# A change to a kernel

A Trainium2 kernel in raw Bass. Each change is traced through the code before it is run; then its result is given, and at the end why.

## The kernel

This version passes the check below. Parts that the changes do not touch are left out, as marked.

~~~python
from contextlib import ExitStack
import concourse.bass as bass
# ... lines 3 to 8 stand in the diff
ACT = mybir.ActivationFunctionType
AX_X = mybir.AxisListType.X
P = 128
EPS = 1e-5
MASKED = -1e10
TOP_K = 2
ROW = 2
def flamingo_gated_layer(nc, x, ctx_in, mask, g_xattn, g_ffn, Wq, bq, Wk, bk, Wv, bv, Wfc, bfc,
                         gate_kernel, w0, w1, wo, out):
    B, S, D = x.shape
    K2 = ctx_in.shape[1]
    HD = 16
    H = D // HD
    QT = S // P
    NT = B * QT
    DC = D // P
    E, _, F = w0.shape
    FC = F // P
    scale = float(HD) ** -0.5
# ... lines 28 to 35 left out
    HK = H * K2
    CH = -(-HK // P)
    first_head = [min(P * c // K2, H - 3) for c in range(CH)]
    VW = HD + 1
    T_GROUPS = [(0, 4), (4, 8), (8, CH)]
    REGION = NT + 1
    MOE_T = NT * TOP_K + E
    SPARE = MOE_T - NT * TOP_K + 1
    RW = D + ROW
    routed = nc.dram_tensor("routed_rows", [(E * REGION + SPARE) * P, RW], F32, kind="Internal").ap()
# ... lines 46 to 68 stand in the diff
        masked = sb("masked", [P, B * K2], BF16)
        own_i = sb("own_i", [P, HC], I32)
# ... lines 71 to 76 stand in the diff
        head_of = sb("head_of", [P, CH, 3])
        token_id = sb("token_id", [P, NT])
        token_i = sb("token_i", [P, NT], I32)
        expert_i = sb("expert_i", [P, 2, E], I32)
# ... lines 81 to 83 left out
        pad_rows = sb("pad_rows", [P, RW])
        pad_i = sb("pad_i", [P, 1], I32)
        xb = sb("xb", [P, 2, QT, D])
        xg = sb("xg", [P, 2, QT, D])
# ... lines 88 to 94 stand in the diff
        mrow = sb("mrow", [P, 2, K2], BF16)
        vbd = sb("vbd", [P, 2, CH, 3, VW])
        prob = sb("prob", [P, 2, CH * P])
        probT = sb("probT", [P, CH, P])
        mx = sb("mx", [P, 2, H])
        rden = sb("rden", [P, H])
        on = sb("on", [P, D])
# ... lines 102 to 136 left out
        tile_i = sb("tile_i", [P, MOE_T], I32)
        tile_f = sb("tile_f", [P, MOE_T])
        past = sb("past", [P, MOE_T, E])
# ... lines 140 to 157 stand in the diff
        psG = ps("psG", [P, 512])
# ... lines 159 to 164 stand in the diff
        wT_ps, wT_sb, tanh_done, valid_done = sem("wT_ps"), sem("wT_sb"), sem("tanh_done"), sem("valid_done")
        stat1, mvar1, eps1, rstd1, xn_done = sem("stat1"), sem("mvar1"), sem("eps1"), sem("rstd1"), sem("xn_done")
# ... lines 167 to 172 stand in the diff
        stat2, mvar2, eps2, rstd2, xn2_done = sem("stat2"), sem("mvar2"), sem("eps2"), sem("rstd2"), sem("xn2_done")
        n2T_ps, n2T_sb, g_ps, r_ps = sem("n2T_ps"), sem("n2T_sb"), sem("g_ps"), sem("r_ps")
        l_cp, l_max, l_idx, l_idf, l_oh, l_any, gap_done = (
            sem(n) for n in ("l_cp", "l_max", "l_idx", "l_idf", "l_oh", "l_any", "gap_done"))
        egap_done, w_sum, w_rec, w_one, w_done = (sem(n) for n in ("egap_done", "w_sum", "w_rec", "w_one", "w_done"))
        pos_done, base_done, pick_done, slotf_done, slot_done = (
            sem(n) for n in ("pos_done", "base_done", "pick_done", "slotf_done", "slot_done"))
# ... lines 180 to 188 stand in the diff
        LOOPS = B // UNR
        PEELED = 2
        def batches(eng, body):
            for b in range(PEELED * UNR):
                body(b, b % UNR, b // UNR)
            with eng.Fori(PEELED, LOOPS - 1) as it:
# ... lines 195 to 198 left out
        def tiles(eng, body, n=MOE_T, unroll=4):
            for u in range(unroll):
                body(u, u, 0)
            with eng.Fori(1, n // unroll - 1) as it:
                for u in range(unroll):
                    body(it * unroll + u, u, it)
            for u in range(unroll):
                body(n - unroll + u, u, n // unroll - 1)
        def known(v, least):
            return not isinstance(v, int) or v >= least
        def below(v, end):
            return not isinstance(v, int) or v < end
        def after(eng, *waits):
            for done, v in waits:
                eng.wait_ge(done, v)
            if waits:
                eng.sem_inc(passed[eng.engine], 1)
        block = ctx.enter_context(nc.Block())
        @block.sync
        def _(sp):
            def load_batch(b, u):
                sp.dma_start(xb[:, u], x_t[b] if isinstance(b, int) else x_t[bass.ds(b, 1)].rearrange("o p t d -> p (o t) d")).then_inc(x_in[u], 16)
                sp.dma_start(cb[:, u], ctx_in[b] if isinstance(b, int) else ctx_in[bass.ds(b, 1)].rearrange("o k d -> k (o d)")).then_inc(ctx_in_s[u], 16)
            sp.dma_start(xb[:, 0], x_t[0]).then_inc(x_in[0], 16)
            sp.dma_start(cb[:, 0], ctx_in[0]).then_inc(ctx_in_s[0], 16)
            for n, w in enumerate((Wk, Wq, Wv, Wfc)):
                sp.dma_start(raw[:, n], w.rearrange("(c p) d -> p c d", p=P)).then_inc(raw_in, 16)
            load_batch(1, 1)
            sp.dma_start(mask_sb, mask.rearrange("b k -> (b k)").rearrange("(o n) -> o n", o=1).to_broadcast([P, B * K2])).then_inc(mask_in, 16)
# ... lines 228 to 237 stand in the diff
                sp.dma_start(dst, x1[:, slot_]).then_inc(x1_out[slot_], 16)
            def batch(b, u, n):
                if known(b, 1):
                    store_x1(b * QT - 1, 1)
                if below(b, B - 2):
                    after(sp, (xn_done, b + 1))
                    after(sp, (xg_done, QT * (b + 1)))
# ... lines 245 to 250 stand in the diff
            for done in scattered:
                sp.wait_ge(done, 32 * NT // 4)
            for e in range(E):
                r = sp.value_load(base_i[0:1, e:e + 1], min_val=e * REGION * P, max_val=e * REGION * P + NT * P)
                sp.dma_start(routed[bass.ds(r, P), :], pad_rows[:]).then_inc(pad_out, 16)
            for s in range(SPARE):
                t0 = (E * REGION + s) * P
                sp.dma_start(routed[t0:t0 + P, :], pad_rows[:]).then_inc(pad_out, 16)
# ... lines 259 to 270 stand in the diff
            gp.dma_start(gates[:, 1:2], gf.to_broadcast([P, 1])).then_inc(gates_in, 16)
            gp.dma_start(bfc_rows[:], bfc.rearrange("(o d) -> o d", o=1).to_broadcast([P, D])).then_inc(const_in, 16)
            with nc.allow_non_contiguous_dma(reason="biases, one word a partition"):
                for n, v in enumerate((bq, bk, bv)):
                    for a in range(DC):
                        gp.dma_start(bias[:, n, a:a + 1], v[a * P:(a + 1) * P].rearrange("(q o) -> q o", o=1)).then_inc(const_in, 16)
            gp.iota(head_i[:], [[P, CH], [-K2, H]], base=0, channel_multiplier=1).then_inc(iota_done, 1)
            gp.iota(own_i[:], [[-HD, HC]], base=0, channel_multiplier=1).then_inc(iota_done, 1)
            gp.iota(token_i[:], [[P, NT]], base=0, channel_multiplier=1).then_inc(iota_done, 1)
            gp.iota(expert_i[:], [[0, 2], [1, E]], base=0, channel_multiplier=0).then_inc(iota_done, 1)
            gp.iota(tile_i[:], [[1, MOE_T]], base=0, channel_multiplier=0).then_inc(iota_done, 1)
            gp.iota(pad_i[:], [[0, 1]], base=NT * P, channel_multiplier=1).then_inc(iota_done, 1)
            gp.memset(ident[:], 0.0).then_inc(iota_done, 1)
            gp.memset(upper[:], 1.0).then_inc(iota_done, 1)
            gp.wait_ge(iota_done, N_IOTA)
            gp.affine_select(out=ident[:], in_=ident[:], compare_op=ALU.not_equal, fill=1.0, base=0,
                             pattern=[[-1, P]], channel_multiplier=1).then_inc(ident_done, 1)
            gp.affine_select(out=upper[:], in_=upper[:], compare_op=ALU.is_gt, fill=0.0, base=0,
                             pattern=[[1, P]], channel_multiplier=-1).then_inc(ident_done, 1)
            def rstd_1(b):
                after(gp, (mvar1, QT * (b + 1)))
                gp.tensor_scalar(ve1[:], mv1[:, :, 1], EPS, 1.0, ALU.add, ALU.mult).then_inc(eps1, 1)
                gp.wait_ge(eps1, b + 1)
                gp.tensor_tensor(rs1[:], ve1[:], half_neg[:], ALU.pow).then_inc(rstd1, 1)
            def spread_keys(b, u):
                after(gp, *([(s_ps, QT * (b - 1))] if known(b, 2) else []))
                gp.tensor_copy(mrow[0:1, u], masked[0:1, bass.ds(b * K2, K2)]).then_inc(mrow_done, 1)
                gp.wait_ge(k_sb, DC * (b + 1))
                for c in range(DC):
                    gp.tensor_tensor(kbd[:, u, c], kT[:, c].rearrange("p (o k) -> p o k", o=1).to_broadcast([P, HC, K2]),
                                     own[:].rearrange("p (h o) -> p h o", o=1).to_broadcast([P, HC, K2]), ALU.mult).then_inc(kbd_done, 1)
            def residual(b, u, n):
# ... lines 303 to 305 left out
                for t in range(QT):
                    gp.tensor_tensor(xg[:, u, t], xb[:, u, t], bfc_rows[:], ALU.add).then_inc(xg_done, 1)
# ... lines 308 to 313 left out
            def rstd_2(i):
                after(gp, (mvar2, i + 1))
                gp.tensor_scalar(ve2[:], mv2[:, 1:2], EPS, 1.0, ALU.add, ALU.mult).then_inc(eps2, 1)
                gp.wait_ge(eps2, i + 1)
                gp.tensor_tensor(rs2[:], ve2[:], half_neg[:, 0:1], ALU.pow).then_inc(rstd2, 1)
            def number_rows(i, u4):
                after(gp, (xn2_done, i + 1))
                gp.tensor_copy(rows[:, u4, :, D], token_id[:, bass.ds(i, 1)].to_broadcast([P, TOP_K])).then_inc(row_id, 1)
            def scatter(i, u4):
                after(gp, (slot_done, i + 1), (w_done, i + 1), (row_copy, i + 1), (row_id, i + 1))
                for k in range(TOP_K):
                    gp.indirect_dma_start(out=routed, out_offset=bass.IndirectOffsetOnAxis(ap=slot[:, u4, k:k + 1], axis=0),
                                          in_=rows[:, u4, k, :], in_offset=None).then_inc(scattered[u4], 16)
            def batch(b, u, n):
                for t in range(QT):
                    i = b * QT + t
                    u4 = u * QT + t
# ... lines 331 to 338 left out
                    if known(i, 3):
                        scatter(i - 3, (u4 - 3) % 4)
                    if t == 1 and below(b, B - 2):
                        spread_keys(b + 2, u)
            batches(gp, batch)
            rstd_2(NT - 1)
# ... lines 345 to 357 stand in the diff
        def _(act):
            act.wait_ge(gates_in, 32)
            act.activation(tanhg[:], gates[:], ACT.Tanh).then_inc(tanh_done, 1)
            for n, name in enumerate(("wk", "wq", "wv", "wfc")):
                act.wait_ge(wT_ps, n + 1)
                act.copy(wT[name][:].rearrange("p c d -> p (c d)"), banks4[:, n]).then_inc(wT_sb, 1)
            act.wait_ge(const_in, 16 * CONST_LOADS)
            def ctx_evac(b):
# ... lines 366 to 374 stand in the diff
            def q_evac(b, u):
                act.wait_ge(q_ps, b + 1)
                for a in range(DC):
                    act.activation(qT[:, u, a], psA[:, a * S:(a + 1) * S], ACT.Identity, bias=bias[:, 0, a:a + 1]).then_inc(q_sb, 1)
            def t_evac(i, g):
# ... lines 380 to 383 left out
                act.copy(probT[:, c0:c1].rearrange("p c q -> p (c q)"), psT[:, 0:(c1 - c0) * P]).then_inc(t_sb, 1)
            def exp_scores(i, t):
                act.wait_ge(s_sub, 2 * (i + 1))
                act.activation(prob[:, t, 0:HK], prob[:, t, 0:HK], ACT.Exp, scale=scale).then_inc(p_done, 1)
            def n2_evac(i):
                act.wait_ge(n2T_ps, i + 1)
                act.copy(xn2T[:].rearrange("p c q -> p (c q)"), psG[:, 0:D]).then_inc(n2T_sb, 1)
            def exp_gap(i):
                act.wait_ge(gap_done, i + 1)
                act.activation(egap[:], gap[:], ACT.Exp).then_inc(egap_done, 1)
            def o_evac(i):
# ... lines 395 to 406 stand in the diff
                for t in range(QT):
                    i = b * QT + t
                    u4 = u * QT + t
                    if known(i, 1):
                        o_evac(i - 1)
                    t_evac(i, 0)
# ... lines 413 to 420 stand in the diff
                    if t == 0 and below(b, B - 1):
                        q_evac(b + 1, 1 - u)
                    if t == 1 and below(b, B - 2):
                        ctx_evac(b + 2)
                    if t == 0 or below(b, B - 1):
# ... lines 426 to 431 stand in the diff
            exp_gap(NT - 2)
            copy_row(NT - 1, 3)
            n2_evac(NT - 1)
# ... lines 435 to 459 stand in the diff
            dve.memset(pad_rows[:, 0:D], 0.0).then_inc(dv_const, 1)
            dve.memset(pad_rows[:, D + 1:D + 2], 0.0).then_inc(valid_done, 1)
            dve.memset(half_neg[:], -0.5).then_inc(valid_done, 1)
            dve.memset(ones[:], 1.0).then_inc(valid_done, 1)
            dve.memset(one_e[:], 1.0).then_inc(valid_done, 1)
            dve.wait_ge(iota_done, N_IOTA)
            dve.tensor_copy(pad_rows[:, D:D + 1], pad_i[:]).then_inc(valid_done, 1)
            dve.tensor_copy(token_id[:], token_i[:]).then_inc(valid_done, 1)
            dve.tensor_copy(expert_f[:], expert_i[:]).then_inc(valid_done, 1)
            dve.tensor_copy(tile_f[:], tile_i[:]).then_inc(valid_done, 1)
            dve.tensor_copy(head_f[:], head_i[:]).then_inc(valid_done, 1)
            dve.tensor_copy(own_f[:], own_i[:]).then_inc(valid_done, 1)
            dve.wait_ge(valid_done, 10)
            dve.tensor_scalar(head_lt[:], head_f[:], K2 - 0.5, None, ALU.is_lt).then_inc(valid_done, 1)
            dve.tensor_scalar(own_lt[:], own_f[:], HD - 0.5, None, ALU.is_lt).then_inc(valid_done, 1)
            dve.tensor_scalar(region0[:], expert_f[:, 0], float(REGION * P), None, ALU.mult).then_inc(valid_done, 1)
            dve.tensor_scalar(base[:], expert_f[:, 0], float(REGION * P), None, ALU.mult).then_inc(valid_done, 1)
            dve.wait_ge(valid_done, 14)
            dve.scalar_tensor_tensor(out=own[:], in0=own_f[:], scalar=-0.5, in1=own_lt[:], op0=ALU.is_gt, op1=ALU.mult).then_inc(valid_done, 1)
            dve.scalar_tensor_tensor(out=head_f[:], in0=head_f[:], scalar=-0.5, in1=head_lt[:], op0=ALU.is_gt, op1=ALU.mult).then_inc(valid_done, 1)
            dve.wait_ge(valid_done, 16)
            for c in range(CH):
                dve.tensor_copy(head_of[:, c], head_f[:, c, first_head[c]:first_head[c] + 3]).then_inc(valid_done, 1)
            dve.wait_ge(valid_done, 16 + CH)
            for u in range(2):
                dve.tensor_copy(vbd[:, u, :, :, HD], head_of[:]).then_inc(valid_done, 1)
            dve.wait_ge(mask_in, 16)
            dve.tensor_scalar(valid[:], mask_sb, 0, None, ALU.not_equal).then_inc(valid_done, 1)
            dve.tensor_scalar(masked[:], mask_sb, 0, MASKED / scale, ALU.is_equal, ALU.mult).then_inc(valid_done, 1)
            dve.wait_ge(const_in, 16 * CONST_LOADS)
            dve.wait_ge(tanh_done, 1)
# ... lines 491 to 497 stand in the diff
                if known(b, 1):
                    dve.wait_ge(rstd1, b)
                for t in range(QT):
                    dve.bn_stats(st1[:, t], xb[:, u, t]).then_inc(stat1, 1)
                after(dve, (stat1, QT * (b + 1)))
                for t in range(QT):
                    dve.bn_aggr(mv1[:, t], st1[:, t]).then_inc(mvar1, 1)
            def norm_1(b, u):
# ... lines 506 to 509 left out
                for t in range(QT):
                    m = dve.tensor_scalar(xn[:, t], xb[:, u, t], mv1[:, t, 0:1], rs1[:, t:t + 1], ALU.subtract, ALU.mult)
                m.then_inc(xn_done, 1)
            def k_evac(b):
                dve.wait_ge(k_ps, b + 1)
                if known(b, 1):
                    dve.wait_ge(kbd_done, DC * b)
# ... lines 517 to 522 stand in the diff
                                  psA[:, 0:CH * 3 * HD].rearrange("p (n d) -> p n d", d=HD),
                                  head_of[:].rearrange("p c (h o) -> p (c h) o", o=1).to_broadcast([P, CH * 3, HD]), ALU.mult).then_inc(v_sb, 1)
            def softmax_shift(i, t):
# ... lines 526 to 532 left out
                for sv, h0, n, k in parts:
                    dve.tensor_tensor(prob[:, t, h0 * K2:(h0 + n * k) * K2].rearrange("p (n h k) -> p n h k", n=n, k=K2), sv,
                                      mx[:, t, h0:h0 + n * k].rearrange("p (n h o) -> p n h o", n=n, o=1).to_broadcast([P, n, k, K2]),
                                      ALU.subtract).then_inc(s_sub, 1)
            def o_norm(i):
                dve.wait_ge(o_ps, i + 1)
                ov = psB[:, 0:H * VW].rearrange("p (h d) -> p h d", d=VW)
                dve.reciprocal(rden[:], ov[:, :, HD]).then_inc(o_rec, 1)
                dve.wait_ge(o_rec, i + 1)
                dve.tensor_tensor(on[:].rearrange("p (h d) -> p h d", d=HD), ov[:, :, 0:HD],
                                  rden[:].rearrange("p (h o) -> p h o", o=1).to_broadcast([P, H, HD]), ALU.mult).then_inc(o_sb, 1)
            def residual_1(i, u, t, b):
# ... lines 545 to 548 left out
                dve.scalar_tensor_tensor(out=x1[:, t], in0=psB[:, 0:D], scalar=tanhg[:, 0:1], in1=xg[:, u, t], op0=ALU.mult, op1=ALU.add).then_inc(x1_done, 1)
# ... lines 550 to 553 left out
            def norm_2(i, t, u4, n):
                dve.wait_ge(rstd2, i + 1)
                dve.wait_ge(mvar2, i + 1)
                if known(n, 1):
                    dve.wait_ge(scattered[u4], 32 * n)
                dve.tensor_scalar(rows[:, u4, 0, 0:D], x1[:, t], mv2[:, 0:1], rs2[:, 0:1], ALU.subtract, ALU.mult).then_inc(xn2_done, 1)
            def choose(i):
                dve.wait_ge(g_ps, i + 1)
                dve.tensor_copy(logit[:], psG[:, D:D + E]).then_inc(l_cp, 1)
# ... lines 563 to 568 left out
                dve.tensor_tensor(gap[:], top[:, 1:2], top[:, 0:1], ALU.subtract).then_inc(gap_done, 1)
# ... lines 570 to 572 left out
                dve.tensor_tensor(chosen[:], expert_f[:], topf[:].rearrange("p (k o) -> p k o", o=1).to_broadcast([P, TOP_K, E]), ALU.is_equal).then_inc(l_oh, 1)
                dve.wait_ge(l_oh, i + 1)
                dve.tensor_tensor(chosen_any[:], chosen[:, 0], chosen[:, 1], ALU.add).then_inc(l_any, 1)
            def place(i, u4):
                dve.wait_ge(r_ps, i + 1)
                dve.tensor_tensor(pos[:], psG[:, D + E:D + 2 * E], base[:], ALU.add).then_inc(pos_done, 1)
                dve.wait_ge(egap_done, i + 1)
                dve.tensor_scalar(wsum[:], egap[:], 1.0, None, ALU.add).then_inc(w_sum, 1)
                dve.wait_ge(pos_done, i + 1)
                dve.tensor_tensor(base[:], psG[:, D + 2 * E:D + 3 * E], base[:], ALU.add).then_inc(base_done, 1)
                dve.tensor_tensor(picked[:], chosen[:], pos[:].rearrange("p (o e) -> p o e", o=1).to_broadcast([P, TOP_K, E]), ALU.mult).then_inc(pick_done, 1)
# ... lines 584 to 586 left out
                dve.tensor_reduce(slotf[:], picked[:], AX_X, ALU.add).then_inc(slotf_done, 1)
                dve.wait_ge(w_rec, i + 1)
                dve.tensor_tensor(rows[:, u4, 0, D + 1:D + 2], wrec[:], tanhg[:, 1:2], ALU.mult).then_inc(w_one, 1)
                dve.wait_ge(slotf_done, i + 1)
                dve.tensor_copy(slot[:, u4], slotf[:]).then_inc(slot_done, 1)
# ... lines 592 to 602 stand in the diff
            def batch(b, u, n):
                for t in range(QT):
                    i = b * QT + t
                    u4 = u * QT + t
                    if t == 0 or below(b, B - 1):
                        softmax_shift(i + 1, 1 - t)
                    if known(i, 1):
                        residual_1(i - 1, u if t else 1 - u, 1 - t, b if t else b - 1)
# ... lines 611 to 627 stand in the diff
            norm_2(NT - 1, 1, 3, LOOPS - 1)
            place(NT - 2, 2)
            choose(NT - 1)
            place(NT - 1, 3)
            steps = [0]
            def step(m):
                m.then_inc(tab, 1)
                steps[0] += 1
                dve.wait_ge(tab, steps[0])
# ... lines 637 to 649 left out
            step(dve.tensor_tensor(past[:], past[:], skip[:].rearrange("p (o e) -> p o e", o=1).to_broadcast([P, MOE_T, E]), ALU.mult))
            step(dve.tensor_reduce(tblk[:], past[:], AX_X, ALU.add))
            step(dve.tensor_tensor(tblk[:], tblk[:], tile_f[:], ALU.add))
            step(dve.tensor_copy(tblk_i[:], tblk[:]))
            dve.engine_nop().then_inc(tab_done, 1)
# ... lines 655 to 678 stand in the diff
            pe.wait_ge(raw_in, 16 * 4)
            for n in range(4):
                for c in range(DC):
                    for o in range(DC):
                        m = pe.transpose(banks4[:, n, (c * DC + o) * P:(c * DC + o + 1) * P], raw[:, n, o, c * P:(c + 1) * P], ident[:])
                m.then_inc(wT_ps, 1)
            def ctx_T(b, u, n):
                pe.wait_ge(ctx_in_s[u], 16 * (n + 1))
                if known(b, 1):
                    pe.wait_ge(k_sb, DC * b)
                for c in range(DC):
# ... lines 690 to 699 stand in the diff
                if known(b, 1):
                    pe.wait_ge(v_sb, b)
                for c in range(DC):
                    for t in range(QT):
                        m = pe.transpose(psA[:, c * S + t * P:c * S + (t + 1) * P], xn[:, t, c * P:(c + 1) * P], ident[:])
                m.then_inc(xT_ps, 1)
            def queries(b):
                pe.wait_ge(xT_sb, b + 1)
                for a in range(2):
# ... lines 709 to 726 stand in the diff
                pe.wait_ge(mrow_done, b + 1)
                if known(i, 1):
                    pe.wait_ge(s_sub, 2 * i)
                for n, h, k in S_BANKS:
                    pe.matmul(psS[:, n, 0:k * K2], ones[0:1, :], mrow[0:1, u].rearrange("p (o k) -> p o k", o=1).to_broadcast([1, k, K2]),
# ... lines 732 to 779 left out
            def rank(i):
                pe.wait_ge(l_any, i + 1)
                pe.matmul(psG[:, D + E:D + 2 * E], upper[:], chosen_any[:], start=True, stop=True)
                pe.matmul(psG[:, D + 2 * E:D + 3 * E], ones[:], chosen_any[:], start=True, stop=True).then_inc(r_ps, 1)
            pe.wait_ge(wT_sb, 4)
            pe.wait_ge(dv_const, 2)
            pe.wait_ge(gate_in, 16)
            ctx_T(0, 0, 0)
# ... lines 788 to 795 stand in the diff
            scores(1, 0, 1, 0)
            def batch(b, u, n):
                more = below(b, B - 1)
                for t in range(QT):
                    i = b * QT + t
                    u4 = u * QT + t
# ... lines 802 to 804 left out
                    if known(i, 2):
                        n2_T(i - 2, (u4 - 2) % 4)
                    if known(i, 1):
# ... lines 808 to 819 stand in the diff
                    if known(i, 2):
                        rank(i - 2)
                    if t == 1 and below(b, B - 2):
# ... lines 823 to 829 left out
            gate(NT - 2)
            rank(NT - 2)
# ... lines 832 to 880 stand in the diff
            g_T(MOE_T - 1, 3)
            down(MOE_T - 1, 3, expert_of(MOE_T - 1))
# ... lines 883 to 886 left out
def kernel(**inputs):
# ... lines 888 to 897 left out
    B, S, D = inputs["x"].shape
# ... lines 899 to 902 left out
~~~

## The check

Each version is built for the chip and then run in the instruction-level simulator with its race detector on. The run must end, and the outputs must be finite and agree with the reference within bounds. A version can fail by a data race, a semaphore race, a deadlock, NaN or inf, wrong values, a read of memory that it has not written, or a refusal by the build. The simulator fills memory that was never written with NaN and refuses most reads of bytes that still belong to an earlier tile. The race detector takes semaphore waits and drains, with what follows from them, as order. Queue order serves between TensorE's matmuls and transposes, except in the row-tile case below; on another engine it does not order a compute instruction's write after an earlier compute instruction's read, whatever the distance. It also counts as data races, when nothing orders them, two engines on one PSUM bank and 32-partition quadrant, reads included; two matmuls from different row tiles of one tiling mode into one bank and quadrant; and two Pool instructions in which different Q7 cores both read or both write the same 16 partitions, the cores being counted from each operand's start partition. A wait on an engine's compute instruction covers its earlier compute instructions. Most reads of SBUF or PSUM bytes last written under another tensor's name are refused, padding included.

## Change 1, to the kernel above

~~~diff
--- before.py
+++ after.py
@@ -3,6 +3,7 @@
 from concourse import mybir
 F32 = mybir.dt.float32
 BF16 = mybir.dt.bfloat16
+F32R = mybir.dt.float32r
 I32 = mybir.dt.int32
 U32 = mybir.dt.uint32
 ALU = mybir.AluOpType
@@ -46,23 +47,38 @@
     x_t = x.rearrange("b (t p) d -> b p t d", p=P)
     gx = g_xattn.rearrange("(o a) -> o a", o=1)
     gf = g_ffn.rearrange("(o a) -> o a", o=1)
-    with ExitStack() as ctx:
+    NQ = E * DC
+    QW = 2 * F + FC // DC * D
+    FR = QW // F
+    assert FR == 3 and FC // DC * D == F and NQ == B // 2
+    EARLY = 2 * DC
+    split_w = nc.dram_tensor("split_weights", [NQ, P, 2 * QW], F32, kind="Internal").ap()
+    with ExitStack() as ctx, ExitStack() as attention:
+        memory = ctx
         def sb(name, shape, dt=F32):
-            return ctx.enter_context(nc.sbuf_tensor(name, shape, dt))
+            return memory.enter_context(nc.sbuf_tensor(name, shape, dt))
         def ps(name, shape, dt=F32):
             return ctx.enter_context(nc.psum_tensor(name, shape, dt))
         def sem(name):
             return ctx.enter_context(nc.semaphore(name))
-        w0_sb = sb("w0_sb", [P, E, DC, F])
-        w1_sb = sb("w1_sb", [P, E, DC, F])
-        wo_sb = sb("wo_sb", [P, E, FC, D])
+        ident = sb("ident", [P, P])
+        texp_i = sb("texp_i", [P, MOE_T], I32)
+        tblk_i = sb("tblk_i", [P, MOE_T], I32)
+        et = sb("et", [P, 4, RW])
+        hs = sb("hs", [P, F])
+        eid = sb("eid", [P, 4], I32)
+        etT = sb("etT", [P, 2, 2, DC, P], F32R)
+        hgT = sb("hgT", [P, 2, FC, P], F32R)
+        memory = attention
+        sb("early_weights", [P, EARLY * 2 * QW])
+        w_raw = sb("w_raw", [P, FR, F])
+        w_part = sb("w_part", [P, 2, FR, F], F32R)
         wT = {n: sb(f"{n}T", [P, DC, D]) for n in ("wq", "wk", "wv", "wfc")}
         gate_sb = sb("gate_sb", [P, DC, E])
         bias = sb("bias", [P, 3, DC])
         bfc_rows = sb("bfc_rows", [P, D])
         gates = sb("gates", [P, 2])
         tanhg = sb("tanhg", [P, 2])
-        ident = sb("ident", [P, P])
         upper = sb("upper", [P, P], BF16)
         ones = sb("ones", [P, P], BF16)
         valid = sb("valid", [P, B * K2], BF16)
@@ -71,6 +87,7 @@
         own_f = sb("own_f", [P, HC])
         own_lt = sb("own_lt", [P, HC])
         own = sb("own", [P, HC])
+        pick_key = sb("pick_key", [K2, 3 * K2], BF16)
         head_i = sb("head_i", [P, CH, H], I32)
         head_f = sb("head_f", [P, CH, H])
         head_lt = sb("head_lt", [P, CH, H])
@@ -88,7 +105,9 @@
         cb = sb("cb", [K2, 2, D])
         xn = sb("xn", [P, QT, D])
         xnT = sb("xnT", [P, DC, S])
-        ctxT = sb("ctxT", [P, DC, 3, K2])
+        ctxT = sb("ctxT", [P, DC, K2])
+        vparts = sb("vparts", [K2, 3, D], BF16)
+        vrest = sb("vrest", [K2, D])
         qT = sb("qT", [P, 2, 2, S])
         kT = sb("kT", [P, DC, K2])
         kbd = sb("kbd", [P, 2, DC, HC, K2])
@@ -140,18 +159,11 @@
         texp = sb("texp", [P, MOE_T])
         texp2 = sb("texp2", [P, MOE_T])
         tblk = sb("tblk", [P, MOE_T])
-        texp_i = sb("texp_i", [P, MOE_T], I32)
-        tblk_i = sb("tblk_i", [P, MOE_T], I32)
+        raw = sb("raw", [P, 4, DC, D])
         mask_sb = prob[:].rearrange("p t n -> p (t n)").bitcast(I32)[:, 0:B * K2]
-        et = sb("et", [P, 4, RW])
-        hbuf = sb("hbuf", [P, 4, F])
-        hs, hg = hbuf[:, 0:2], hbuf[:, 2:4]
-        raw = hbuf[:].rearrange("p n (c d) -> p n c d", c=DC)
-        kbd_flat = kbd[:].rearrange("p u c h k -> p (u c h k)")
-        hgT = kbd_flat[:, 0:2 * F].rearrange("p (u c q) -> p u c q", u=2, c=FC)
-        etT = kbd_flat[:, 2 * F:2 * F + 2 * D].rearrange("p (u c q) -> p u c q", u=2, c=DC)
-        ey = sb("ey", [P, 2, D])
-        eid = sb("eid", [P, 4], I32)
+        attention.close()
+        memory = ctx
+        w_all = sb("w_all", [P, NQ, 2, FR, F], F32R)
         banks4 = ps("banks4", [P, 4, 512])
         psS, psK = banks4[:, 0:3], banks4[:, 3]
         psT = ps("psT", [P, 512])
@@ -159,6 +171,7 @@
         psA = ps("psA", [P, 512])
         psB = ps("psB", [P, 512])
         raw_in, const_in, mask_in, gates_in = sem("raw_in"), sem("const_in"), sem("mask_in"), sem("gates_in")
+        raw_w, w_lo, w_hi, split_out, w_in = sem("raw_w"), sem("w_lo"), sem("w_hi"), sem("split_out"), sem("w_in")
         gate_in, moe_in, x_in, ctx_in_s = sem("gate_in"), sem("moe_in"), [sem("x_in0"), sem("x_in1")], [sem("ctx_in0"), sem("ctx_in1")]
         x1_out, pad_out, scattered = [sem("x1_out0"), sem("x1_out1")], sem("pad_out"), [sem(f"scattered{j}") for j in range(4)]
         iota_done, ident_done, dv_const, sel_done = sem("iota_done"), sem("ident_done"), sem("dv_const"), sem("sel_done")
@@ -167,6 +180,7 @@
         xg_done, kbd_done, mrow_done = sem("xg_done"), sem("kbd_done"), sem("mrow_done")
         ctxT_ps, ctxT_sb, xT_ps, xT_sb = sem("ctxT_ps"), sem("ctxT_sb"), sem("xT_ps"), sem("xT_sb")
         k_ps, k_sb, q_ps, q_sb, v_ps, v_sb = (sem(n) for n in ("k_ps", "k_sb", "q_ps", "q_sb", "v_ps", "v_sb"))
+        v_nat, v_part, v_rest = sem("v_nat"), sem("v_part"), sem("v_rest")
         s_ps, s_max, s_sub, p_done = sem("s_ps"), sem("s_max"), sem("s_sub"), sem("p_done")
         t_ps, t_sb, o_ps, o_rec, o_sb = sem("t_ps"), sem("t_sb"), sem("o_ps"), sem("o_rec"), sem("o_sb")
         oT_ps, oT_sb, y_ps, x1_done = sem("oT_ps"), sem("oT_sb"), sem("y_ps"), sem("x1_done")
@@ -180,9 +194,9 @@
         row_copy, row_id = sem("row_copy"), sem("row_id")
         passed = {e.engine: sem(f"passed{n}") for n, e in enumerate((nc.sync, nc.gpsimd, nc.vector))}
         tab, tab_done = sem("tab"), sem("tab_done")
-        et_in, etT_ps, etT_sb, h0_ps, h1_ps = [sem(f"et_in{j}") for j in range(4)], sem("etT_ps"), sem("etT_sb"), sem("h0_ps"), sem("h1_ps")
-        hs_done, hg_done, hgT_ps, hgT_sb, ey_ps, ey_done, eid_done, added = (
-            sem(n) for n in ("hs_done", "hg_done", "hgT_ps", "hgT_sb", "ey_ps", "ey_done", "eid_done", "added"))
+        et_in, etT_ps, etT_hi, etT_lo, h0_ps, h1_ps = [sem(f"et_in{j}") for j in range(4)], sem("etT_ps"), sem("etT_hi"), sem("etT_lo"), sem("h0_ps"), sem("h1_ps")
+        hs_done, hg_done, hgT_ps, hgT_hi, hgT_lo, ey_ps, ey_done, eid_done, added = (
+            sem(n) for n in ("hs_done", "hg_done", "hgT_ps", "hgT_hi", "hgT_lo", "ey_ps", "ey_done", "eid_done", "added"))
         CONST_LOADS = 1 + 3 * 2
         N_IOTA, N_SEL = 8, 3
         UNR = 2
@@ -228,10 +242,22 @@
             sp.dma_start(gate_sb[:], gate_kernel.rearrange("(c p) e -> p c e", p=P)).then_inc(gate_in, 16)
             sp.wait_ge(dv_const, 1)
             sp.dma_start(out[NT * P:NT * P + P, :], pad_rows[:, 0:D]).then_inc(pad_out, 16)
-            for e in range(E):
-                sp.dma_start(w0_sb[:, e], w0[e].rearrange("(c p) f -> p c f", p=P)).then_inc(moe_in, 16)
-                sp.dma_start(w1_sb[:, e], w1[e].rearrange("(c p) f -> p c f", p=P)).then_inc(moe_in, 16)
-                sp.dma_start(wo_sb[:, e], wo[e].rearrange("(c p) d -> p c d", p=P)).then_inc(moe_in, 16)
+            def load_piece(q):
+                for n, w in enumerate((w0, w1)):
+                    rows_ = w.rearrange("e k f -> (e k) f")
+                    sp.dma_start(w_raw[:, n], rows_[bass.ds(q * P, P), :]).then_inc(raw_w, 16)
+                rows_ = wo.rearrange("e k d -> (e k) d")
+                src = rows_[bass.ds(q * 2 * P, 2 * P), :].rearrange("(o p) d -> p o d", o=2)
+                sp.dma_start(w_raw[:, 2].rearrange("p (o d) -> p o d", o=2), src).then_inc(raw_w, 16)
+            def store_piece(q):
+                sp.wait_ge(w_lo, FR * (q + 1))
+                dst = split_w[q] if isinstance(q, int) else split_w[bass.ds(q, 1)].rearrange("o p n -> p (o n)")
+                sp.dma_start(dst, w_part[:].rearrange("p s r f -> p (s r f)").bitcast(F32)).then_inc(split_out, 16)
+            def fetch_piece(q):
+                if q:
+                    sp.wait_ge(w_in, 16 * q)
+                sp.dma_start(w_all[:, q].rearrange("p s r f -> p (s r f)").bitcast(F32), split_w[q]).then_inc(w_in, 16)
+            load_piece(0)
             def store_x1(i, slot_):
                 sp.wait_ge(x1_done, i + 1)
                 dst = out[i * P:(i + 1) * P, :] if isinstance(i, int) else out[bass.ds(i * P, P), :]
@@ -245,6 +271,14 @@
                     after(sp, (ctxT_ps, b + 1))
                     load_batch(b + 2, u)
                 store_x1(b * QT, 0)
+                if not below(b, B - UNR):
+                    sp.wait_ge(split_out, 16 * (LOOPS - 1))
+                    for q in range(u * DC, (u + 1) * DC):
+                        fetch_piece(q)
+                if u == 1:
+                    store_piece(n)
+                    if below(b, B - 1):
+                        load_piece(n + 1)
             batches(sp, batch)
             store_x1(NT - 1, 1)
             sp.wait_ge(tab_done, 1)
@@ -259,12 +293,9 @@
             sp.wait_ge(pad_out, 16 * (1 + E + SPARE))
             for done in x1_out:
                 sp.wait_ge(done, 16 * B)
-            def load_rows(t, u, q):
-                if known(t, 4):
-                    after(sp, (ey_done, t - 3), (eid_done, t - 3))
-                r = sp.value_load(tblk_i[0:1, bass.ds(t, 1)], min_val=0, max_val=E * REGION + SPARE - 1)
-                sp.dma_start(et[:, u], routed[bass.ds(r * P, P), :]).then_inc(et_in[u], 16)
-            tiles(sp, load_rows)
+            sp.wait_ge(split_out, 16 * NQ)
+            for q in range(EARLY, NQ):
+                fetch_piece(q)
         @block.gpsimd
         def _(gp):
             gp.dma_start(gates[:, 0:1], gx.to_broadcast([P, 1])).then_inc(gates_in, 16)
@@ -345,13 +376,21 @@
             number_rows(NT - 1, 3)
             for i in range(NT - 3, NT):
                 scatter(i, i % 4)
+            def load_rows(t, u):
+                r = gp.value_load(tblk_i[0:1, bass.ds(t, 1)], min_val=0, max_val=E * REGION + SPARE - 1)
+                gp.dma_start(et[:, u], routed[bass.ds(r * P, P), :]).then_inc(et_in[u], 16)
             def add_rows(t, u, q):
                 after(gp, (ey_done, t + 1), (eid_done, t + 1), *([(added, 16 * t)] if known(t, 1) else []))
                 gp.indirect_dma_start(out=out, out_offset=bass.IndirectOffsetOnAxis(ap=eid[:, u:u + 1], axis=0),
-                                      in_=ey[:, u % 2, :], in_offset=None, compute_op=ALU.add).then_inc(added, 16)
+                                      in_=et[:, u, 0:D], in_offset=None, compute_op=ALU.add).then_inc(added, 16)
+                if below(t, MOE_T - 3) and known(t, 1):
+                    load_rows(t + 3, (u + 3) % 4)
+            gp.wait_ge(tab_done, 1)
             for done in x1_out:
                 gp.wait_ge(done, 16 * B)
             gp.wait_ge(pad_out, 16 * (1 + E + SPARE))
+            for u in range(4):
+                load_rows(u, u)
             tiles(gp, add_rows)
             gp.wait_ge(added, 16 * MOE_T)
         @block.scalar
@@ -366,9 +405,7 @@
                 act.wait_ge(ctxT_ps, b + 1)
                 if known(b, 1):
                     act.wait_ge(v_ps, b)
-                for c in range(DC):
-                    src = psK[:, c * K2:(c + 1) * K2].rearrange("p (o k) -> p o k", o=1).to_broadcast([P, 3, K2])
-                    act.copy(ctxT[:, c], src).then_inc(ctxT_sb, 1)
+                act.copy(ctxT[:].rearrange("p c k -> p (c k)"), psK[:, 0:DC * K2]).then_inc(ctxT_sb, 1)
             def x_evac(b):
                 act.wait_ge(xT_ps, b + 1)
                 act.copy(xnT[:].rearrange("p c s -> p (c s)"), psA[:]).then_inc(xT_sb, 1)
@@ -395,12 +432,21 @@
                 act.wait_ge(oT_ps, i + 1)
                 for c in range(DC):
                     act.activation(onT[:, c], psB[:, c * P:(c + 1) * P], ACT.Identity, bias=bias[:, 2, c:c + 1]).then_inc(oT_sb, 1)
+            def split_high(q, r):
+                act.wait_ge(raw_w, 16 * 3 * (q + 1))
+                if known(q, 1):
+                    act.wait_ge(split_out, 16 * q)
+                act.copy(w_part[:, 0, r], w_raw[:, r]).then_inc(w_hi, 1)
             def copy_row(i, u4):
                 act.wait_ge(xn2_done, i + 1)
                 act.copy(rows[:, u4, 1, 0:D], rows[:, u4, 0, 0:D]).then_inc(row_copy, 1)
+            def v_first(b):
+                act.wait_ge(v_nat, b + 1)
+                act.copy(vparts[:, 0], psA[0:K2, 0:D]).then_inc(v_part, 1)
             ctx_evac(0)
             x_evac(0)
             q_evac(0, 0)
+            v_first(0)
             ctx_evac(1)
             exp_scores(0, 0)
             def batch(b, u, n):
@@ -413,8 +459,8 @@
                     if known(i, 2):
                         n2_evac(i - 2)
                     t_evac(i, 1)
-                    if t == 0 and below(b, B - 1):
-                        x_evac(b + 1)
+                    if below(b, B - 1):
+                        x_evac(b + 1) if t == 0 else v_first(b + 1)
                     t_evac(i, 2)
                     if known(i, 2):
                         exp_gap(i - 2)
@@ -426,6 +472,8 @@
                         exp_scores(i + 1, 1 - t)
                     if known(i, 1):
                         copy_row(i - 1, (u4 - 1) % 4)
+                    if u4 < FR:
+                        split_high(n, u4)
             batches(act, batch)
             o_evac(NT - 1)
             n2_evac(NT - 2)
@@ -435,25 +483,31 @@
             exp_gap(NT - 1)
             def e_evac(t, u):
                 act.wait_ge(etT_ps, t + 1)
-                act.copy(etT[:, u % 2].rearrange("p c q -> p (c q)"), psG[:, 0:D]).then_inc(etT_sb, 1)
+                act.copy(etT[:, u % 2, 0].rearrange("p c q -> p (c q)"), psG[:, 0:D]).then_inc(etT_hi, 1)
             def silu(t, u):
                 act.wait_ge(h0_ps, t + 1)
-                if known(t, 2):
-                    act.wait_ge(hg_done, t - 1)
-                act.activation(hs[:, u % 2], banks4[:, u % 2], ACT.Silu).then_inc(hs_done, 1)
+                if known(t, 1):
+                    act.wait_ge(hgT_ps, t)
+                act.activation(hs[:], banks4[:, u % 2], ACT.Silu).then_inc(hs_done, 1)
+            def g_evac(t):
+                act.wait_ge(hgT_ps, t + 1)
+                if known(t, 1):
+                    act.wait_ge(ey_ps, t)
+                act.copy(hgT[:, 0].rearrange("p c q -> p (c q)"), psT[:]).then_inc(hgT_hi, 1)
             def y_evac(t, u):
                 act.wait_ge(ey_ps, t + 1)
-                if known(t, 2):
-                    act.wait_ge(added, 16 * (t - 1))
-                act.activation(ey[:, u % 2], psB[:, 0:D], ACT.Copy, scale=et[:, u, D + 1:D + 2]).then_inc(ey_done, 1)
+                act.activation(et[:, u, 0:D], psB[:, 0:D], ACT.Copy, scale=et[:, u, D + 1:D + 2]).then_inc(ey_done, 1)
             e_evac(0, 0)
             def tile(t, u, q):
+                silu(t, u)
+                if known(t, 1):
+                    g_evac(t - 1)
                 if below(t, MOE_T - 1):
                     e_evac(t + 1, u + 1)
-                silu(t, u)
                 if known(t, 1):
                     y_evac(t - 1, (u - 1) % 4)
             tiles(act, tile)
+            g_evac(MOE_T - 1)
             y_evac(MOE_T - 1, 3)
         @block.vector
         def _(dve):
@@ -491,7 +545,9 @@
             dve.tensor_scalar(bfc_rows[:], bfc_rows[:], tanhg[:, 0:1], None, ALU.mult).then_inc(valid_done, 1)
             dve.wait_ge(valid_done, 21 + CH)
             dve.memset(prob[:, :, HK:CH * P], 0.0).then_inc(valid_done, 1)
-            dve.wait_ge(valid_done, 22 + CH)
+            dve.wait_ge(ident_done, 2)
+            dve.tensor_copy(pick_key[:].rearrange("p (o k) -> p o k", o=3), ident[0:K2, 0:K2].rearrange("p (o k) -> p o k", o=1).to_broadcast([K2, 3, K2])).then_inc(valid_done, 1)
+            dve.wait_ge(valid_done, 23 + CH)
             dve.engine_nop().then_inc(dv_const, 1)
             def stats_1(b, u, n):
                 dve.wait_ge(x_in[u], 16 * (n + 1))
@@ -517,6 +573,13 @@
                 for a in range(DC):
                     dve.scalar_tensor_tensor(out=kT[:, a], in0=psK[:, a * K2:(a + 1) * K2], scalar=bias[:, 1, a:a + 1],
                                              in1=valid[:, bass.ds(b * K2, K2)], op0=ALU.add, op1=ALU.mult).then_inc(k_sb, 1)
+            def v_split(b):
+                dve.wait_ge(v_part, 3 * b + 1)
+                dve.tensor_tensor(vrest[:], psA[0:K2, 0:D], vparts[:, 0], ALU.subtract).then_inc(v_rest, 1)
+                dve.wait_ge(v_rest, b + 1)
+                dve.tensor_copy(vparts[:, 1], vrest[:]).then_inc(v_part, 1)
+                dve.wait_ge(v_part, 3 * b + 2)
+                dve.tensor_tensor(vparts[:, 2], vrest[:], vparts[:, 1], ALU.subtract).then_inc(v_part, 1)
             def v_evac(b, u):
                 dve.wait_ge(v_ps, b + 1)
                 dve.tensor_tensor(vbd[:, u, :, :, 0:HD].rearrange("p c h d -> p (c h) d"),
@@ -592,11 +655,15 @@
                 dve.wait_ge(w_one, i + 1)
                 dve.tensor_tensor(rows[:, u4, 1, D + 1:D + 2], rows[:, u4, 0, D + 1:D + 2], egap[:], ALU.mult).then_inc(w_done, 1)
                 dve.wait_ge(base_done, i + 1)
+            def split_low(q, r):
+                dve.wait_ge(w_hi, FR * q + r + 1)
+                dve.tensor_tensor(w_part[:, 1, r], w_raw[:, r], w_part[:, 0, r].bitcast(F32), ALU.subtract).then_inc(w_lo, 1)
             stats_1(0, 0, 0)
             norm_1(0, 0)
             stats_1(1, 1, 0)
             k_evac(0)
             norm_1(1, 1)
+            v_split(0)
             v_evac(0, 0)
             k_evac(1)
             softmax_shift(0, 0)
@@ -611,17 +678,21 @@
                     if known(i, 2):
                         choose(i - 2)
                     if t == 1 and below(b, B - 1):
-                        v_evac(b + 1, 1 - u)
+                        v_split(b + 1)
                     if t == 1 and below(b, B - 2):
                         stats_1(b + 2, u, n + 1)
                     if known(i, 1):
                         norm_2(i - 1, 1 - t, (u4 - 1) % 4, n if u4 else n - 1)
+                    if t == 1 and below(b, B - 1):
+                        v_evac(b + 1, 1 - u)
                     o_norm(i)
                     if known(i, 2):
                         place(i - 2, (u4 - 2) % 4)
                     if t == 1 and below(b, B - 2):
                         k_evac(b + 2)
                         norm_1(b + 2, u)
+                    if u4 < FR:
+                        split_low(n, u4)
             batches(dve, batch)
             residual_1(NT - 1, 1, 1, B - 1)
             choose(NT - 2)
@@ -655,24 +726,28 @@
             def glu(t, u):
                 dve.wait_ge(h1_ps, t + 1)
                 dve.wait_ge(hs_done, t + 1)
-                if known(t, 2):
-                    dve.wait_ge(hgT_ps, t - 1)
-                dve.tensor_tensor(hg[:, u % 2], banks4[:, 2 + u % 2], hs[:, u % 2], ALU.mult).then_inc(hg_done, 1)
-            def g_evac(t, u):
-                dve.wait_ge(hgT_ps, t + 1)
-                if known(t, 2):
-                    dve.wait_ge(ey_ps, t - 1)
-                dve.tensor_copy(hgT[:, u % 2].rearrange("p c q -> p (c q)"), psT[:]).then_inc(hgT_sb, 1)
+                dve.tensor_tensor(hs[:], banks4[:, 2 + u % 2], hs[:], ALU.mult).then_inc(hg_done, 1)
+            def g_low(t):
+                dve.wait_ge(hgT_hi, t + 1)
+                dve.tensor_tensor(hgT[:, 1].rearrange("p c q -> p (c q)"), psT[:], hgT[:, 0].rearrange("p c q -> p (c q)").bitcast(F32),
+                                  ALU.subtract).then_inc(hgT_lo, 1)
+            def e_low(t, u):
+                dve.wait_ge(etT_hi, t + 1)
+                dve.tensor_tensor(etT[:, u % 2, 1].rearrange("p c q -> p (c q)"), psG[:, 0:D],
+                                  etT[:, u % 2, 0].rearrange("p c q -> p (c q)").bitcast(F32), ALU.subtract).then_inc(etT_lo, 1)
+            e_low(0, 0)
             def tile(t, u, q):
+                if known(t, 1):
+                    g_low(t - 1)
                 dve.wait_ge(et_in[u], 16 * (q + 1))
                 if known(t, 4):
                     dve.wait_ge(added, 16 * (t - 3))
                 dve.tensor_copy(eid[:, u:u + 1], et[:, u, D:D + 1]).then_inc(eid_done, 1)
-                if known(t, 1):
-                    g_evac(t - 1, (u - 1) % 4)
+                if below(t, MOE_T - 1):
+                    e_low(t + 1, u + 1)
                 glu(t, u)
             tiles(dve, tile)
-            g_evac(MOE_T - 1, 3)
+            g_low(MOE_T - 1)
         @block.tensor
         def _(pe):
             pe.wait_ge(ident_done, 2)
@@ -690,10 +765,10 @@
                     m = pe.transpose(psK[:, c * K2:(c + 1) * K2], cb[:, u, c * P:(c + 1) * P], ident[0:K2, 0:K2])
                 m.then_inc(ctxT_ps, 1)
             def keys(b):
-                pe.wait_ge(ctxT_sb, DC * (b + 1))
+                pe.wait_ge(ctxT_sb, b + 1)
                 for a in range(2):
                     for c in range(DC):
-                        m = pe.matmul(psK[:, a * K2:(a + 1) * K2], wT["wk"][:, c, a * P:(a + 1) * P], ctxT[:, c, 0], start=(c == 0), stop=(c == DC - 1))
+                        m = pe.matmul(psK[:, a * K2:(a + 1) * K2], wT["wk"][:, c, a * P:(a + 1) * P], ctxT[:, c], start=(c == 0), stop=(c == DC - 1))
                 m.then_inc(k_ps, 1)
             def x_T(b):
                 pe.wait_ge(xn_done, b + 1)
@@ -709,18 +784,19 @@
                     for c in range(DC):
                         m = pe.matmul(psA[:, a * S:(a + 1) * S], wT["wq"][:, c, a * P:(a + 1) * P], xnT[:, c], start=(c == 0), stop=(c == DC - 1))
                 m.then_inc(q_ps, 1)
-            def values(b, part):
-                if part == 0:
-                    pe.wait_ge(q_sb, DC * (b + 1))
-                half = CH // 2
-                for j in range(half * part, half * part + half if part == 0 else CH):
+            def values(b):
+                pe.wait_ge(q_sb, DC * (b + 1))
+                for c in range(DC):
+                    m = pe.matmul(psA[0:K2, 0:D], ctxT[:, c], wT["wv"][:, c], start=(c == 0), stop=(c == DC - 1))
+                m.then_inc(v_nat, 1)
+            def flatten_values(b):
+                pe.wait_ge(v_part, 3 * (b + 1))
+                for j in range(CH):
                     s = P * j % K2
                     h = first_head[j]
-                    for c in range(DC):
-                        lhsT = ctxT[:, c].rearrange("p o k -> p (o k)")[:, s:s + P]
-                        m = pe.matmul(psA[:, j * 3 * HD:(j + 1) * 3 * HD], lhsT, wT["wv"][:, c, h * HD:(h + 3) * HD], start=(c == 0), stop=(c == DC - 1))
-                if part == 1:
-                    m.then_inc(v_ps, 1)
+                    for n in range(3):
+                        m = pe.matmul(psA[:, j * 3 * HD:(j + 1) * 3 * HD], pick_key[:, s:s + P], vparts[:, n, h * HD:(h + 3) * HD], start=(n == 0), stop=(n == 2))
+                m.then_inc(v_ps, 1)
             def scores(i, u, t, b):
                 pe.wait_ge(q_sb, DC * (b + 1))
                 pe.wait_ge(kbd_done, DC * (b + 1))
@@ -788,8 +864,8 @@
             x_T(0)
             keys(0)
             queries(0)
-            values(0, 0)
-            values(0, 1)
+            values(0)
+            flatten_values(0)
             ctx_T(1, 1, 0)
             scores(0, 0, 0, 0)
             keys(1)
@@ -808,12 +884,12 @@
                         project(i - 1)
                     prob_T(i, t, 1)
                     if more:
-                        x_T(b + 1) if t == 0 else values(b + 1, 0)
+                        x_T(b + 1) if t == 0 else values(b + 1)
                     if known(i, 2):
                         gate(i - 2)
                     prob_T(i, t, 2)
                     if more:
-                        queries(b + 1) if t == 0 else values(b + 1, 1)
+                        queries(b + 1) if t == 0 else flatten_values(b + 1)
                     if t == 1 and below(b, B - 2):
                         ctx_T(b + 2, u, n + 1)
                     attend(i, u, b)
@@ -832,49 +908,55 @@
             n2_T(NT - 1, 3)
             gate(NT - 1)
             rank(NT - 1)
-            pe.wait_ge(moe_in, 16 * 3 * E)
             pe.wait_ge(tab_done, 1)
+            PARTS = ((0, 0), (0, 1), (1, 0))
             def e_T(t, u, q):
                 pe.wait_ge(et_in[u], 16 * (q + 1))
                 if known(t, 1):
-                    pe.wait_ge(etT_sb, t)
+                    pe.wait_ge(etT_lo, t)
                 for c in range(DC):
                     m = pe.transpose(psG[:, c * P:(c + 1) * P], et[:, u, c * P:(c + 1) * P], ident[:])
                 m.then_inc(etT_ps, 1)
-            def up(t, u, e, w, bank, done):
-                for c in range(DC):
-                    m = pe.matmul(banks4[:, bank], etT[:, u % 2, c], w[:].rearrange("p e c f -> p (e c) f")[:, bass.ds(e * DC + c, 1), :].rearrange("p o f -> p (o f)"),
-                                  start=(c == 0), stop=(c == DC - 1))
+            w_runs = w_all[:].rearrange("p q s r f -> p (q s r) f")
+            def weight(e, c, part, run):
+                return w_runs[:, bass.ds(((e * DC + c) * 2 + part) * FR + run, 1), :].rearrange("p o f -> p (o f)")
+            def up(t, u, e, n, bank, done):
+                steps = [(a, w, c) for a, w in PARTS for c in range(DC)]
+                for j, (a, w, c) in enumerate(steps):
+                    m = pe.matmul(banks4[:, bank], etT[:, u % 2, a, c], weight(e, c, w, n), start=(j == 0), stop=(j == len(steps) - 1))
                 m.then_inc(done, 1)
             def g_T(t, u):
                 pe.wait_ge(hg_done, t + 1)
                 if known(t, 1):
-                    pe.wait_ge(hgT_sb, t)
+                    pe.wait_ge(hgT_lo, t)
                 for c in range(FC):
-                    m = pe.transpose(psT[:, c * P:(c + 1) * P], hg[:, u % 2, c * P:(c + 1) * P], ident[:])
+                    m = pe.transpose(psT[:, c * P:(c + 1) * P], hs[:, c * P:(c + 1) * P], ident[:])
                 m.then_inc(hgT_ps, 1)
             def down(t, u, e):
-                pe.wait_ge(hgT_sb, t + 1)
+                pe.wait_ge(hgT_hi, t + 1)
                 if known(t, 1):
                     pe.wait_ge(ey_done, t)
-                for c in range(FC):
-                    m = pe.matmul(psB[:, 0:D], hgT[:, u % 2, c], wo_sb[:].rearrange("p e c d -> p (e c) d")[:, bass.ds(e * FC + c, 1), :].rearrange("p o d -> p (o d)"),
-                                  start=(c == 0), stop=(c == FC - 1))
+                steps = [(a, w, c) for a, w in PARTS for c in range(FC)]
+                for j, (a, w, c) in enumerate(steps):
+                    if (a, c) == (1, 0):
+                        pe.wait_ge(hgT_lo, t + 1)
+                    m = pe.matmul(psB[:, 0:D], hgT[:, a, c], weight(e, c // 2, w, 2)[:, c % 2 * D:(c % 2 + 1) * D], start=(j == 0), stop=(j == len(steps) - 1))
                 m.then_inc(ey_ps, 1)
             def expert_of(t):
                 return pe.value_load(texp_i[0:1, bass.ds(t, 1)], min_val=0, max_val=E - 1)
             e_T(0, 0, 0)
             def tile(t, u, q):
                 e = expert_of(t)
-                pe.wait_ge(etT_sb, t + 1)
+                pe.wait_ge(w_in, (e + 1) * (DC * 16))
+                pe.wait_ge(etT_lo, t + 1)
                 if known(t, 2):
                     pe.wait_ge(hg_done, t - 1)
-                up(t, u, e, w0_sb, u % 2, h0_ps)
+                up(t, u, e, 0, u % 2, h0_ps)
                 if known(t, 1):
                     g_T(t - 1, (u - 1) % 4)
                 if below(t, MOE_T - 1):
                     e_T(t + 1, (u + 1) % 4, q + (u == 3))
-                up(t, u, e, w1_sb, 2 + u % 2, h1_ps)
+                up(t, u, e, 1, 2 + u % 2, h1_ps)
                 if known(t, 1):
                     down(t - 1, (u - 1) % 4, expert_of(t - 1))
             tiles(pe, tile)
~~~

### Trace

1. The hunks in order:
- F32R is added.
- `split_w` in DRAM, and an `attention` stack that is closed before `w_all` is allocated.
- `pick_key`, a single-copy `ctxT`, `vparts`, `vrest`; `raw` gets its own bytes; `hbuf`, `ey` and the `kbd` aliases go.
- New semaphores `raw_w`, `w_lo`, `w_hi`, `split_out`, `w_in`, `v_nat`, `v_part`, `v_rest`, and hi/lo pairs for `etT` and `hgT`.
- SP loads, stores and fetches weight pieces; row loads move to Pool.
- ACT: `split_high`, `v_first`, `g_evac`, in-place `y_evac`.
- DVE: `v_split`, `split_low`, `g_low`, `e_low`; `v_evac` moves after `norm_2`.
- PE: `values` plus `flatten_values`, and three-term F32R `up`/`down`.

2. Shapes. `psT` holds FC·P = 512, so F=512 and FC=4; D=256 gives DC=2. QW=1536 and FR=3, as asserted. E is not printed. For E=8: NQ=16, B=32, NT=64, MOE_T=136, LOOPS=16.

3. Does it fit? `w_all` is 16·2·3·512·4 = 196608 bytes. The persistent tensors are ident 512, two tables 1088, et 4128, hs 2048, eid 16, etT 4096, hgT 4096. The sum is 212592. The Trainium skill's SBUF page gives about 208 KiB usable, so only a few hundred bytes remain, and rounding eid to 32 keeps it inside. With E=4 there is ample room. In the attention phase, the 98304 bytes of weights become 49152+6144+12288, less than before even with etT and hgT added. It fits narrowly if nothing unseen takes those few hundred bytes.

4. Piece layout. q=e·DC+c, and rows q·128 of `(e k) f` are chunk c of expert e. For wo, rows q·256 are chunks 2c and 2c+1; `down` reads `weight(e, c // 2, w, 2)` at `c % 2 * D`. The run index `((e*DC+c)*2+part)*FR+run` matches `p (q s r) f`. Layout agrees.

5. Splitting pipeline. `load_piece(0)` puts raw_w at 48. ACT at u4=0,1,2 waits 48 and raises w_hi to 3; DVE raises w_lo to 3; SP at b=1 waits 3, stores, then loads piece 1. Overwriting `w_raw` is ordered by w_lo, which follows w_hi. For q=1, `act.wait_ge(split_out, 16 * q)` guards `w_part`, and w_hi carries that to DVE. At q=15 the load is skipped by `below(b, B - 1)`. Could three DMAs sharing `raw_w` mix? Each wait needs the full total, and the next three are issued only after it was met.

6. Can SP stall? `store_piece(n)` needs DVE iteration 4n+2, while the preceding `store_x1(b*QT, 0)` already needs iteration 4n+3. ACT's `split_high(n+1,0)` is in iteration 4n+4. No cycle.

7. Early fetch. At b=30 SP waits split_out 240 and fetches q=0,1; at b=31, q=2,3. That is 4·12288 = 49152 bytes, exactly `early_weights`, which nobody else touches. `w_in` is serialised by `sp.wait_ge(w_in, 16 * q)`, so PE's `(e + 1) * (DC * 16)` is unambiguous.

8. Late fetch, q=4..15, lands on live attention tensors. Which accesses must be over?
- DVE and PE: `tab_done` follows the table steps and `place(NT-1)`, which waited r_ps, hence gate and `xn2T` too.
- ACT: `exp_gap(NT-1)` through egap_done; `copy_row` through row_copy, then `scattered`.
- Pool: `scattered` waits cover rows, slot and token_id.
- DMAs from `pad_rows` and `x1`: pad_out and x1_out waits. `w_part`: `sp.wait_ge(split_out, 16 * NQ)`.

Later code uses only ident, tables, et, hs, eid, etT, hgT and `w_all`. No attention tensor is read afterwards under its old name.

9. Values. `values(b)` waits q_sb and writes psA; ACT waits v_nat and writes part 0; DVE waits `3 * b + 1`, then its own v_rest and v_part; PE waits `3 * (b + 1)`. The two incrementing engines alternate through waits. `vparts` reuse: v_nat(b+1) follows flatten(b) on PE. `ctxT` reuse: `act.wait_ge(v_ps, b)` covers values(b-1). ACT and DVE read psA in turn, and PE's next `x_T` waits v_sb. Three bf16 parts of an fp32 times a 0/1 selector lose almost nothing. `pick_key[:, s:s+P]` selects key (s+p) mod K2, as the tripled ctxT did.

10. New dependence: PE `flatten_values` waits on DVE `v_split`, which follows `softmax_shift(i+1)`. Would that need scores issued later? The prologue issues `scores(1, 0, 1, 0)` before the loop, so scores run one iteration ahead; the loop's call is in left-out lines. `residual_1(i-1)` needs `project(i-1)` and `choose(i-2)` needs `gate(i-2)`, both printed before flatten. `v_evac` before `o_norm` is fine as flatten precedes `attend`. The new order on printed lines has no cycle.

11. Setup counts: `pick_key` adds one valid_done, and 22+CH becomes 23+CH. It reads ident after `ident_done` 2, and PE sees it through dv_const.

12. Expert loop, t=0: `load_rows(0..3)` come after `pad_out`, which SP raised only after `scattered`, so routed is complete. PE waits etT_lo 1, then up0, e_T(1), up1. ACT: silu(0), e_evac(1). DVE: eid, e_low(1), glu(0). No wait precedes its producer.

13. Middle t. PE: up0(t), g_T(t-1) on hg_done t, e_T(t+1) on etT_lo t+1, up1(t), down(t-1). ACT: silu(t) waits hgT_ps t, so single `hs` is free; g_evac(t-1) waits ey_ps t-1, so single hgT is free. DVE: g_low(t-1) after hgT_hi, e_low(t+1) after etT_hi t+2, glu(t). In PE, up0(t) and g_T(t-1) wait for nothing behind silu(t), so silu(t) does not deadlock. In psT and psG, DVE reads only after ACT, and PE writes only after the lo semaphore. Result banks are guarded by hg_done t-1 and ey_done.

14. `et` reuse. Pool at t waits ey_done t+1, eid_done t+1 and added 16t, then loads tile t+3 into slot (t-1)%4, whose add is done. Tile 4 loads at t=1, tile 135 at t=132. eid reuse waits `added, 16 * (t - 3)`. In-place `y_evac` follows ey_ps, after e_T's read, and writes columns other than D and D+1.

15. Operands. Both sides of `up` and `down` are F32R; hi parts are written by ACT and lo parts by DVE as F32R. DMAs are F32 on both sides, so no cast on SP. Dropping lo·lo costs little. `down` waits hgT_lo before (1,0).

16. Weighing. No fault was found. The riskiest access is the late fetch over attention memory, closed by `tab_done`, scattered, pad_out, x1_out and `split_out, 16 * NQ`. Residual risks are the margin of a few hundred bytes and the builder's view of overlapping tensors. The forecast is a pass.

Verdict before the run: it passes the check (chance of passing: 77 in 100).

### Result

The version passed the check.

## Why change 1 passed

A near version failed with a semaphore race:

~~~text
SemaphoreRace: Pool (I-1017) waits for semaphore $214 added >= 16, which can be met by Pool (I-1009) (incremented it to 16) and also by Pool (I-1015) (incremented it to 32): on hardware the wait may pass after either.
~~~

From that version to this one:

~~~diff
--- before.py
+++ after.py
@@ -381,9 +381,8 @@
                 gp.dma_start(et[:, u], routed[bass.ds(r * P, P), :]).then_inc(et_in[u], 16)
             def add_rows(t, u, q):
-                after(gp, (ey_done, t + 1), (eid_done, t + 1))
+                after(gp, (ey_done, t + 1), (eid_done, t + 1), *([(added, 16 * t)] if known(t, 1) else []))
                 gp.indirect_dma_start(out=out, out_offset=bass.IndirectOffsetOnAxis(ap=eid[:, u:u + 1], axis=0),
                                       in_=et[:, u, 0:D], in_offset=None, compute_op=ALU.add).then_inc(added, 16)
                 if below(t, MOE_T - 3) and known(t, 1):
-                    after(gp, (added, 16 * t))
                     load_rows(t + 3, (u + 3) % 4)
             gp.wait_ge(tab_done, 1)
~~~

The riskiest place is Pool's `add_rows`. Every accumulating DMA increments the single semaphore `added`, and each one both frees an `et` slot and updates rows of `out`.

The passing version puts `(added, 16 * t)` inside the `after(...)` that precedes `gp.indirect_dma_start`. Add t is therefore issued only when add t-1 has completed. At most one add is in flight, so each value of `added` has one possible source. That also keeps DVE's `dve.wait_ge(added, 16 * (t - 3))` unambiguous. `load_rows(t + 3, (u + 3) % 4)` then refills the slot whose add has finished.

The near version waited for `16 * t` only after issuing add t. At t=1 the wait I-1017 for 16 could be met by I-1009 (to 16) or I-1015 (to 32), likely adds 0 and 1. The message gives the rule for the race.

The DMA page gives the hardware reason: two DMAs in flight sharing one semaphore can fill each other's count. The reload could then overwrite a slot still being read. The page also says accumulates on the same bytes need a semaphore wait between them. On a chip this is harmful by that page; not run.

The trace in hindsight. The forecast was right. Step 14 decided it in part: it used `added` 16t for slot reuse, but never asked whether two adds in flight could both meet that wait, nor whether accumulates on `out` could overlap.

Step 12 is false in "`pad_out`, which SP raised only after `scattered`". The first 16 come from the early store to `out` after `dv_const`; only the full `16 * (1 + E + SPARE)` needs the later stores, which is what Pool waits for.

Step 2 guessed E=8, so the 212592-byte sum and the narrow margin in step 3 rest on that guess; the sum recounts correctly under it. Step 10 rested partly on left-out lines. The pass settles the doubts about space and overlapping tensors for the build and the simulator only.

To carry over. When a rolling DMA loop counts completions on one semaphore and a wait needs less than the full total of the DMAs that may be in flight, check that the next DMA is ordered after the wait for the previous one or after that DMA's completion, especially where the DMAs accumulate into one tensor or free a buffer for reload.
